# A change to a kernel

A Trainium2 kernel in Tile for eight cores. Each change is traced through the code before it is run; then its result is given, and at the end why.

## The inputs

From the reference program:

~~~python
kernel_name = 'mk_adj_resnorm_d2_adj_r2_fb0e44'
_drawn_inputs = setup_float32
def setup_float32(seed: int=0):
    np.random.seed(seed)
    _w = jnp.asarray
    def _rec_inputs():
        import jax
        import jax.numpy as jnp
        _gk = jax.random.key(0)
        x = -0.0002928 + 1 * jax.random.normal(jax.random.fold_in(_gk, 1), (32, 256, 256), jnp.float32)
        _w = (1.0 + jnp.arange(256, dtype=jnp.float32)) ** (-0.5)
        _w = _w / _w.mean()
        _pij = jnp.clip(0.015625 * _w[:, None] * _w[None, :], 0.0, 1.0)
        _a = jax.random.uniform(jax.random.fold_in(_gk, 2), (32, 256, 256)) < _pij
        _a = jnp.logical_or(_a, jnp.swapaxes(_a, -1, -2))
        _a = jnp.logical_or(_a, jnp.eye(256, dtype=bool))
        _af = _a.astype(jnp.float32)
        _af = _af * jax.random.uniform(jax.random.fold_in(_gk, 3), (32, 256, 256), jnp.float32, 0.05, 1)
        adj = _af
        return (x, adj)
    x, adj = _rec_inputs()
    def _L0_gnn_setup():
        import jax, jax.numpy as jnp
        import numpy as np
        B, N, DIN, DOUT, K = (4, 1024, 256, 256, 3)
        key = jax.random.key(0)
        ks = jax.random.split(key, 8)
        X = jax.random.normal(ks[0], (B, N, DIN), dtype=jnp.float32)
        A = jax.random.uniform(ks[1], (B, N, N), dtype=jnp.float32)
        Wv = jax.random.normal(ks[2], (DIN, DOUT), dtype=jnp.float32) * 0.02
        bv = jax.random.normal(ks[3], (DOUT,), dtype=jnp.float32) * 0.02
        aw = jax.random.normal(ks[4], (2 * DOUT, 1), dtype=jnp.float32) * 0.05
        ab = jax.random.normal(ks[5], (1,), dtype=jnp.float32) * 0.05
        Wk = jax.random.normal(ks[6], (K, DIN, DOUT), dtype=jnp.float32) * 0.02
        bk = jax.random.normal(ks[7], (K, DOUT), dtype=jnp.float32) * 0.02
        return {'X': X, 'A': A, 'Wv': Wv, 'bv': bv, 'aw': aw, 'ab': ab, 'Wk': Wk, 'bk': bk}
    _L0_gnn_all = _L0_gnn_setup()
    _L0_gnn_in = {k: v for k, v in _L0_gnn_all.items() if k in ('Wv', 'bv', 'aw', 'ab', 'Wk', 'bk')}
    del _L0_gnn_all
    def _L1_gnn_setup():
        import jax, jax.numpy as jnp
        import numpy as np
        EPS = 1e-06
        key = jax.random.key(0)
        k1, k2, k3 = jax.random.split(key, 3)
        B, N, F, O = (8, 2048, 256, 256)
        x = jax.random.normal(k1, (B, N, F), dtype=jnp.float32)
        adj = jax.random.uniform(k2, (B, N, N), dtype=jnp.float32)
        W = jax.random.normal(k3, (O, 2 * F), dtype=jnp.float32) * (1.0 / np.sqrt(2 * F))
        return {'x': x, 'adj': adj, 'W': W}
    _L1_gnn_all = _L1_gnn_setup()
    _L1_gnn_in = {k: v for k, v in _L1_gnn_all.items() if k in ('W',)}
    del _L1_gnn_all
    return {'x': x, 'adj': adj, 'L0_gnn_Wv': _L0_gnn_in['Wv'], 'L0_gnn_bv': _L0_gnn_in['bv'], 'L0_gnn_aw': _L0_gnn_in['aw'], 'L0_gnn_ab': _L0_gnn_in['ab'], 'L0_gnn_Wk': _L0_gnn_in['Wk'], 'L0_gnn_bk': _L0_gnn_in['bk'], 'L1_gnn_W': _L1_gnn_in['W']}
def setup_float32(seed=0):
    import zlib
    import numpy as np
    out = dict(_drawn_inputs(seed))
    spreads = {}
    factors = {'L0_gnn_Wv': 3.249, 'L0_gnn_bv': 8.0, 'L0_gnn_aw': 3.373}
    for name, (base, spread) in spreads.items():
        noise = np.random.default_rng([zlib.crc32(name.encode()), seed]).standard_normal(out[name].shape)
        drawn = base * np.exp(spread * noise) if base else spread * noise
        out[name] = jnp.asarray(drawn.astype(out[name].dtype))
    for name, factor in factors.items():
        out[name] = (out[name] * factor).astype(out[name].dtype)
    return out
def setup_inputs():
    return {k: jnp.asarray(v).astype(jnp.bfloat16) for k, v in setup_float32(0).items()}
~~~

## The kernel

This version passes the check below.

~~~python
from concourse import bass, mybir
from concourse.libnrt import PhysicalAddress, logical_to_physical_core_id
from concourse.replica_groups import get_dma_mask_from_physical
BF = mybir.dt.bfloat16
F32 = mybir.dt.float32
ACT = mybir.ActivationFunctionType
ALU = mybir.AluOpType
G = 4
N = 256
D = 256
def input_shard_spec():
    b = (("core_a", "core_b", "hbm"), None, None)
    return {"x": b, "adj": b}
def setup(nc, cp, wp, ps, ins, st):
    ident = cp.tile([128, 128], BF, name="ident")
    nc.gpsimd.memset(ident[:], 0.0)
    nc.gpsimd.affine_select(
        out=ident[:], in_=ident[:], compare_op=ALU.not_equal, fill=1.0, base=0,
        pattern=[[-1, 128]], channel_multiplier=1,
    )
    ones = cp.tile([128, 128], BF, name="ones")
    nc.vector.memset(ones[:], 1.0)
    mhalf = cp.tile([128, 2], F32, name="mhalf")
    nc.gpsimd.memset(mhalf[:], -0.5)
    wv = cp.tile([128, 2, 256], BF, name="wv")
    awb = cp.tile([128, 2, 256], BF, name="awb")
    bvb = cp.tile([128, 256], BF, name="bvb")
    abb = cp.tile([128, 1], BF, name="abb")
    wk = cp.tile([128, 3, 2, 256], BF, name="wk")
    bk = cp.tile([3, 256], BF, name="bk")
    w1 = cp.tile([128, 2, 512], BF, name="w1")
    nc.sync.dma_start(out=wv[:], in_=ins["L0_gnn_Wv"].rearrange("(k p) o -> p k o", p=128))
    aw = ins["L0_gnn_aw"].rearrange("(h o) one -> one h o", h=2)
    nc.gpsimd.dma_start(out=awb[:], in_=aw.broadcast_to([128, 2, 256]))
    nc.gpsimd.dma_start(out=bvb[:], in_=ins["L0_gnn_bv"].rearrange("(one o) -> one o", one=1).broadcast_to([128, 256]))
    nc.gpsimd.dma_start(out=abb[:], in_=ins["L0_gnn_ab"].rearrange("(one o) -> one o", one=1).broadcast_to([128, 1]))
    nc.scalar.dma_start(out=wk[:], in_=ins["L0_gnn_Wk"].rearrange("n (k p) o -> p n k o", p=128))
    nc.gpsimd.dma_start(out=bk[:], in_=ins["L0_gnn_bk"][:, :])
    nc.scalar.dma_start(out=w1[:], in_=ins["L1_gnn_W"].rearrange("(k p) f -> p k f", p=128))
    junk = cp.tile([128, 256], F32, name="junk")
    wa = cp.tile([128, 2, 2], F32, name="wa")
    for h in range(2):
        for k in range(2):
            nc.vector.tensor_tensor_reduce(
                out=junk[:], in0=wv[:, k, :], in1=awb[:, h, :], scale=1.0, scalar=0.0,
                op0=ALU.mult, op1=ALU.add, accum_out=wa[:, k, h:h + 1])
    wsj = cp.tile([128, 2, 1], BF, name="wsj")
    nc.vector.tensor_copy(out=wsj[:], in_=wa[:, :, 0:1])
    wsi = cp.tile([128, 2, 128], BF, name="wsi")
    for k in range(2):
        nc.vector.tensor_scalar(out=wsi[:, k, :], in0=ones[:], scalar1=wa[:, k, 1:2], scalar2=None, op0=ALU.mult)
    aws = cp.tile([128, 256], F32, name="aws")
    nc.vector.tensor_tensor(out=aws[:], in0=awb[:, 0, :], in1=awb[:, 1, :], op=ALU.add)
    c0 = cp.tile([128, 1], F32, name="c0")
    nc.vector.tensor_tensor_reduce(out=junk[:], in0=bvb[:], in1=aws[:], scale=1.0, scalar=0.0,
                                   op0=ALU.mult, op1=ALU.add, accum_out=c0[:])
    cc = cp.tile([128, 1], F32, name="cc")
    nc.vector.tensor_tensor(out=cc[:], in0=c0[:], in1=abb[:], op=ALU.add)
    wt = cp.tile([128, 2, 2, 256], BF, name="wt")
    for h in range(2):
        tp = ps.tile([128, 1024], BF, name="tp", tag="ps")
        for k in range(2):
            for o in range(2):
                nc.tensor.transpose(tp[:, k * 256 + o * 128:k * 256 + o * 128 + 128],
                                    w1[:, o, h * 256 + k * 128:h * 256 + k * 128 + 128], ident[:])
        nc.vector.tensor_copy(out=wt[:, h, :, :], in_=tp[:, 0:512].rearrange("p (k o) -> p k o", k=2))
    st.update(ident=ident, ones=ones, mhalf=mhalf, wk=wk, bk=bk, wt=wt, wsj=wsj, wsi=wsi, cc=cc)
def rstd(nc, wp, st, acc, eps, name):
    v = wp.tile([128, 2], F32, name=name + "v", tag=name + "v")
    if isinstance(eps, float):
        nc.gpsimd.tensor_scalar(out=v[:], in0=acc[:], scalar1=1.0 / D, scalar2=eps, op0=ALU.mult, op1=ALU.add)
    else:
        nc.vector.scalar_tensor_tensor(out=v[:], in0=acc[:], scalar=1.0 / D, in1=eps[:], op0=ALU.mult, op1=ALU.add)
    r = wp.tile([128, 2], F32, name=name, tag=name)
    nc.gpsimd.tensor_tensor(out=r[:], in0=v[:], in1=st["mhalf"][:], op=ALU.pow)
    return r
def graph(nc, wp, ps, st, x, a, out):
    ident, ones, wk, bk, wt = (st[k] for k in ("ident", "ones", "wk", "bk", "wt"))
    def T(shape, dt, name):
        return wp.tile(shape, dt, name=name, tag=name)
    def P(name, dt=F32):
        return ps.tile([128, 512 if dt == F32 else 1024], dt, name=name, tag="ps")
    mm = nc.tensor.matmul
    tp = P("tp", BF)
    for src, base in ((x, 0), (a, 512)):
        for k in range(2):
            for t in range(2):
                nc.tensor.transpose(tp[:, base + k * 256 + t * 128:base + k * 256 + t * 128 + 128],
                                    src[:, t, k * 128:k * 128 + 128], ident[:])
    xat = T([128, 2, 2, 256], BF, "xat")
    nc.vector.tensor_copy(out=xat[:], in_=tp[:].rearrange("p (m k o) -> p m k o", m=2, k=2))
    xt, at = xat[:, 0], xat[:, 1]
    pe = P("pe")
    for k in range(2):
        mm(pe[:, 0:256], lhsT=st["wsi"][:, k, :], rhs=xt[:, k, :], start=k == 0, stop=k == 1)
    for t in range(2):
        for k in range(2):
            mm(pe[:, 256 + t:257 + t], lhsT=xt[:, k, t * 128:t * 128 + 128], rhs=st["wsj"][:, k, :], start=k == 0, stop=k == 1)
    for t in range(2):
        for k in range(2):
            mm(pe[:, 258 + t:259 + t], lhsT=at[:, k, t * 128:t * 128 + 128], rhs=ones[:, 0:1], start=k == 0, stop=k == 1)
    sj = T([128, 2], F32, "sj")
    nc.vector.tensor_scalar(out=sj[:], in0=pe[:, 256:258], scalar1=st["cc"][:], scalar2=None, op0=ALU.add)
    dg = T([128, 2], F32, "dg")
    nc.vector.tensor_scalar(out=dg[:], in0=pe[:, 258:260], scalar1=1e-6, scalar2=None, op0=ALU.max)
    ed = T([128, 2], F32, "ed")
    nc.vector.scalar_tensor_tensor(out=ed[:], in0=dg[:], scalar=1e-5, in1=dg[:], op0=ALU.mult, op1=ALU.mult)
    s2 = T([128, 2], F32, "s2")
    nc.vector.tensor_scalar(out=s2[:], in0=sj[:], scalar1=0.2, scalar2=None, op0=ALU.mult)
    e1 = T([128, 2, 256], BF, "e1")
    e2 = T([128, 2, 256], BF, "e2")
    for t in range(2):
        nc.scalar.activation(out=e1[:, t, :], in_=pe[:, 0:256], func=ACT.Exp, bias=sj[:, t:t + 1], scale=1.0)
        nc.scalar.activation(out=e2[:, t, :], in_=pe[:, 0:256], func=ACT.Exp, bias=s2[:, t:t + 1], scale=0.2)
    ex = T([128, 2, 256], BF, "ex")
    nc.vector.tensor_tensor(out=ex[:], in0=e1[:], in1=e2[:], op=ALU.max)
    al = T([128, 2, 256], BF, "al")
    nc.vector.tensor_tensor(out=al[:], in0=ex[:], in1=at, op=ALU.mult)
    pr = P("pr")
    for t in range(2):
        for k in range(2):
            mm(pr[:, 256 + t:257 + t], lhsT=al[:, k, t * 128:t * 128 + 128], rhs=ones[:, 0:1], start=k == 0, stop=k == 1)
    sp = T([128, 2], F32, "sp")
    nc.vector.tensor_scalar(out=sp[:], in0=pr[:, 256:258], scalar1=1e-12, scalar2=None, op0=ALU.add)
    rs = T([128, 2], F32, "rs")
    nc.vector.reciprocal(out=rs[:], in_=sp[:])
    dr = T([128, 2, 128], BF, "dr")
    for t in range(2):
        nc.vector.tensor_scalar(out=dr[:, t, :], in0=ident[:], scalar1=rs[:, t:t + 1], scalar2=None, op0=ALU.mult)
    mm(pr[:, 0:256], lhsT=ones[:], rhs=dr[:].rearrange("p t i -> p (t i)"), start=True, stop=True)
    tt = T([128, 2, 256], BF, "tt")
    nc.vector.tensor_tensor(out=tt[:], in0=al[:], in1=pr[:, 0:256].rearrange("p (one i) -> p one i", one=1).broadcast_to([128, 2, 256]), op=ALU.mult)
    p1 = P("p1")
    for f in range(2):
        for k in range(2):
            mm(p1[:, f * 256:f * 256 + 256], lhsT=x[:, k, f * 128:f * 128 + 128], rhs=tt[:, k, :], start=k == 0, stop=k == 1)
    r1 = T([128, 2, 256], BF, "r1")
    nc.scalar.copy(out=r1[:], in_=p1[:].rearrange("p (f i) -> p f i", f=2))
    pu = P("pu")
    for t in range(2):
        for k in range(2):
            mm(pu[:, t * 256:t * 256 + 256], lhsT=xt[:, k, t * 128:t * 128 + 128], rhs=wk[:, 1, k, :], start=k == 0, stop=False)
        for k in range(2):
            mm(pu[:, t * 256:t * 256 + 256], lhsT=r1[:, k, t * 128:t * 128 + 128], rhs=wk[:, 2, k, :], start=False, stop=k == 1)
    u = T([128, 2, 256], BF, "u")
    nc.scalar.copy(out=u[:], in_=pu[:].rearrange("p (f i) -> p f i", f=2))
    ph = P("ph")
    for t in range(2):
        o = ph[:, t * 256:t * 256 + 256]
        for k in range(2):
            mm(o, lhsT=xt[:, k, t * 128:t * 128 + 128], rhs=wk[:, 0, k, :], start=k == 0, stop=False)
        mm(o, lhsT=ones[0:3, :], rhs=bk[:], start=False, stop=False)
        for k in range(2):
            mm(o, lhsT=tt[:, k, t * 128:t * 128 + 128], rhs=u[:, k, :], start=False, stop=k == 1)
    def norm_stats(p, res, name):
        z = T([128, 2, 256], BF, name + "z")
        sm = T([128, 2], F32, name + "s")
        for t in range(2):
            nc.vector.scalar_tensor_tensor(out=z[:, t, :], in0=p[:, t * 256:t * 256 + 256], scalar=0.0, in1=res[:, t, :],
                                           op0=ALU.max, op1=ALU.add, accum_out=sm[:, t:t + 1])
        nm = T([128, 2], F32, name + "m")
        nc.vector.tensor_scalar(out=nm[:], in0=sm[:], scalar1=-1.0 / D, scalar2=None, op0=ALU.mult)
        jk = T([128, 256], BF, name + "j")
        va = T([128, 2], F32, name + "q")
        for t in range(2):
            nc.scalar.activation(out=jk[:], in_=z[:, t, :], func=ACT.Square, bias=nm[:, t:t + 1], scale=1.0, accum_out=va[:, t:t + 1])
        return z, nm, va
    z, nm, va = norm_stats(ph, x, "a")
    rz = rstd(nc, wp, st, va, 1e-5, "rz")
    x1 = T([128, 2, 256], BF, "x1")
    xd = T([128, 2, 256], BF, "xd")
    rd = T([128, 2], F32, "rd")
    nc.vector.tensor_tensor(out=rd[:], in0=rz[:], in1=dg[:], op=ALU.mult)
    for t in range(2):
        nc.vector.tensor_scalar(out=xd[:, t, :], in0=z[:, t, :], scalar1=nm[:, t:t + 1], scalar2=rd[:, t:t + 1], op0=ALU.add, op1=ALU.mult)
        nc.vector.tensor_scalar(out=x1[:, t, :], in0=z[:, t, :], scalar1=nm[:, t:t + 1], scalar2=rz[:, t:t + 1], op0=ALU.add, op1=ALU.mult)
    pq = P("pq", BF)
    for k in range(2):
        for t in range(2):
            nc.tensor.transpose(pq[:, k * 256 + t * 128:k * 256 + t * 128 + 128], xd[:, t, k * 128:k * 128 + 128], ident[:])
    xdt = T([128, 2, 256], BF, "xdt")
    nc.scalar.copy(out=xdt[:], in_=pq[:, 0:512].rearrange("p (f i) -> p f i", f=2))
    p2 = P("p2")
    for f in range(2):
        for k in range(2):
            mm(p2[:, f * 256:f * 256 + 256], lhsT=x1[:, k, f * 128:f * 128 + 128], rhs=at[:, k, :], start=k == 0, stop=k == 1)
    ax = T([128, 2, 256], BF, "ax")
    nc.scalar.copy(out=ax[:], in_=p2[:].rearrange("p (f i) -> p f i", f=2))
    po = P("po")
    for t in range(2):
        o = po[:, t * 256:t * 256 + 256]
        for k in range(2):
            mm(o, lhsT=xdt[:, k, t * 128:t * 128 + 128], rhs=wt[:, 0, k, :], start=k == 0, stop=False)
        for k in range(2):
            mm(o, lhsT=ax[:, k, t * 128:t * 128 + 128], rhs=wt[:, 1, k, :], start=False, stop=k == 1)
    y, nm2, va2 = norm_stats(po, xd, "b")
    ry = rstd(nc, wp, st, va2, ed, "ry")
    for t in range(2):
        nc.vector.tensor_scalar(out=out[:, t, :], in0=y[:, t, :], scalar1=nm2[:, t:t + 1], scalar2=ry[:, t:t + 1], op0=ALU.add, op1=ALU.mult)
def kernel(tc, ins, outs):
    nc = tc.nc
    out = outs[0]
    with tc.sbuf_pool(name="const", bufs=1) as cp, tc.sbuf_pool(name="work", bufs=2) as wp, \
            tc.psum_pool(name="ps", bufs=8) as ps:
        xs, As = [], []
        for g in range(G):
            x = cp.tile([128, 2, 256], BF, name=f"x{g}")
            a = cp.tile([128, 2, 256], BF, name=f"a{g}")
            nc.sync.dma_start(out=x[:], in_=ins["x"][g].rearrange("(t p) d -> p t d", p=128))
            nc.sync.dma_start(out=a[:], in_=ins["adj"][g].rearrange("(t p) d -> p t d", p=128))
            xs.append(x)
            As.append(a)
        st = {}
        setup(nc, cp, wp, ps, ins, st)
        every = [cp.tile([128, 8, 2, 256], BF, name=f"ev{g}") for g in range(G)]
        with tc.collective(replica_groups=[list(range(8))], shared_outs=[e[:] for e in every], sems=G) as cc:
            for g in range(G):
                graph(nc, wp, ps, st, xs[g], As[g], every[g][:, 0])
                gather(tc, cc, cc.sems[g], every[g], out.rearrange("(r g) (t p) d -> g p r t d", r=8, p=128)[g])
def route(arm):
    node = arm.node_id_4
    first = arm.logical - arm.logical % 8
    phys = [logical_to_physical_core_id(first + r, node) for r in range(8)]
    masks = [get_dma_mask_from_physical(p, phys[0]) for p in phys]
    return arm.logical % 8, PhysicalAddress.from_phys(phys[0], node), masks
def gather(tc, cc, sem, every, out):
    nc = tc.nc
    for arm in tc.SwitchCoreId([mybir.EngineType.Pool, mybir.EngineType.SP], n=128):
        me, pa, masks = route(arm)
        if me == 0:
            cc.wait_entry_barrier(synchronizes=[every[:, 1]])
            cc.wait_inc(sem, sum(m.bit_count() for m in masks[1:]), acquire=[every[:]])
            for t in range(2):
                nc.sync.dma_start(out=out[:, :, t, :], in_=every[:, :, t, :])
        else:
            cc.remote_dma(every[:, me], every[:, 0], remote_sem=sem, pid=pa.pnc, routing_id=pa.rid, dma_engine_mask=masks[me])
~~~

## The check

Each version is built for the chip and then run in the instruction-level simulator with its race detector on. The run must end, and the outputs must be finite and agree with the reference within bounds. A version can fail by a data race, a semaphore race, a deadlock, NaN or inf, wrong values, a read of memory that it has not written, or a refusal by the build. The simulator fills memory that was never written with NaN and refuses most reads of bytes that still belong to an earlier tile. Tile gives a tile its slot at its first write; tiles of one tag take their slots in the order in which the code first writes them, while other ready work may be reordered; a deadlock over slots is found when the kernel is built.

## Change 1, to the kernel above

~~~diff
--- before.py
+++ after.py
@@ -5,230 +5,376 @@
 F32 = mybir.dt.float32
 ACT = mybir.ActivationFunctionType
 ALU = mybir.AluOpType
+ENG = mybir.EngineType
 G = 4
 N = 256
 D = 256
+HOP = 130
+STAGGER = 2500
 def input_shard_spec():
     b = (("core_a", "core_b", "hbm"), None, None)
     return {"x": b, "adj": b}
-def setup(nc, cp, wp, ps, ins, st):
-    ident = cp.tile([128, 128], BF, name="ident")
+class Plan:
+    def __init__(self):
+        self.ops = []
+        self.writer, self.readers, self.avail = {}, {}, {}
+    def add(self, g, eng, dur, fn, reads=(), writes=()):
+        i = len(self.ops)
+        deps, t0 = set(), 0
+        for r in reads:
+            if r in self.writer:
+                deps.add(self.writer[r])
+            t0 = max(t0, self.avail.get(r, 0))
+        for w in writes:
+            deps.update(self.readers.get(w, ()))
+            if w in self.writer:
+                deps.add(self.writer[w])
+        for r in reads:
+            self.readers.setdefault(r, []).append(i)
+        for w in writes:
+            self.writer[w] = i
+            self.readers[w] = []
+        deps.discard(i)
+        self.ops.append((g, eng, dur, fn, sorted(deps), t0))
+    def run(self):
+        ops = self.ops
+        n = len(ops)
+        tail = [0] * n
+        succ = [[] for _ in range(n)]
+        for i, o in enumerate(ops):
+            for d in o[4]:
+                succ[d].append(i)
+        for i in reversed(range(n)):
+            o = ops[i]
+            tail[i] = o[2] + max([tail[s] + (HOP if ops[s][1] != o[1] else 0) for s in succ[i]], default=0)
+        left = [len(o[4]) for o in ops]
+        ready = [o[5] for o in ops]
+        free = {}
+        cand = [i for i in range(n) if not left[i]]
+        done = 0
+        while cand:
+            best = None
+            for i in cand:
+                g, eng = ops[i][0], ops[i][1]
+                s = max(free.get(eng, 0), ready[i])
+                key = (s, -(tail[i] - g * STAGGER))
+                if best is None or key < best[0]:
+                    best = (key, i)
+            i = best[1]
+            cand.remove(i)
+            g, eng, dur, fn, _, _ = ops[i]
+            s = best[0][0]
+            free[eng] = s + dur
+            fn()
+            for j in succ[i]:
+                ready[j] = max(ready[j], s + dur + (HOP if ops[j][1] != eng else 0))
+                left[j] -= 1
+                if not left[j]:
+                    cand.append(j)
+            done = max(done, s + dur)
+        return done
+def kernel_ops(nc, plan, cp, ps, st, xs, As, outs):
+    add = plan.add
+    P_, A_, V_, L_ = "pe", "act", "dve", "pool"
+    mm = nc.tensor.matmul
+    ident, ones, mhalf, wk, bkp, wt, wsj, wsi, cc = (
+        st[k] for k in ("ident", "ones", "mhalf", "wk", "bkp", "wt", "wsj", "wsi", "cc"))
+    wv, awb, bvb, abb, w1 = (st[k] for k in ("wv", "awb", "bvb", "abb", "w1"))
+    def MM(n):
+        return int(n * 0.5)
+    junk = cp.tile([128, 256], F32, name="junk")
+    wa = cp.tile([128, 2, 2], F32, name="wa")
+    for h in (1, 0):
+        for k in range(2):
+            add(-2, V_, 335, lambda h=h, k=k: nc.vector.tensor_tensor_reduce(
+                out=junk[:], in0=wv[:, k, :], in1=awb[:, h, :], scale=1.0, scalar=0.0,
+                op0=ALU.mult, op1=ALU.add, accum_out=wa[:, k, h:h + 1]), ["wv", "awb"], [f"wa{h}{k}"])
+    for k in range(2):
+        add(-2, V_, 160, lambda k=k: nc.vector.tensor_scalar(
+            out=wsi[:, k, :], in0=ones[:], scalar1=wa[:, k, 1:2], scalar2=None, op0=ALU.mult),
+            [f"wa1{k}", "ones"], [f"wsi{k}"])
+    add(-2, V_, 75, lambda: nc.vector.tensor_copy(out=wsj[:], in_=wa[:, :, 0:1]), ["wa00", "wa01"], ["wsj"])
+    aws = cp.tile([128, 256], F32, name="aws")
+    c0 = cp.tile([128, 1], F32, name="c0")
+    add(-2, L_, 550, lambda: nc.gpsimd.tensor_tensor(out=aws[:], in0=awb[:, 0, :], in1=awb[:, 1, :], op=ALU.add), ["awb"], ["aws"])
+    add(-2, V_, 335, lambda: nc.vector.tensor_tensor_reduce(
+        out=junk[:], in0=bvb[:], in1=aws[:], scale=1.0, scalar=0.0,
+        op0=ALU.mult, op1=ALU.add, accum_out=c0[:]), ["bvb", "aws"], ["c0"])
+    add(-2, V_, 75, lambda: nc.vector.tensor_tensor(out=cc[:], in0=c0[:], in1=abb[:], op=ALU.add), ["c0", "abb"], ["cc"])
+    slot = [0] * G
+    def bank(g, dt=F32):
+        s = slot[g] % 2
+        slot[g] += 1
+        return ps.tile([128, 512 if dt == F32 else 1024], dt, name=f"b{g}{s}", tag=f"b{g}{s}"), f"b{g}{s}"
+    def weights_t(g):
+        for h in range(2):
+            box = {}
+            s = slot[g] % 2
+            slot[g] += 1
+            key = f"b{g}{s}"
+            def tr(h=h, s=s, box=box):
+                box["t"] = ps.tile([128, 1024], BF, name=f"b{g}{s}", tag=f"b{g}{s}")
+                for k in range(2):
+                    for o in range(2):
+                        nc.tensor.transpose(box["t"][:, k * 256 + o * 128:k * 256 + o * 128 + 128],
+                                            w1[:, o, h * 256 + k * 128:h * 256 + k * 128 + 128], ident[:])
+            add(g, P_, MM(512), tr, ["w1", "ident"], [key])
+            add(g, V_, 331, lambda h=h, box=box: nc.vector.tensor_copy(
+                out=wt[:, h, :, :], in_=box["t"][:, 0:512].rearrange("p (k o) -> p k o", k=2)), [key], [f"wt{h}"])
+    def graph(g, x, a, out):
+        nx, na = f"x{g}", f"a{g}"
+        def T(shape, dt, name):
+            return cp.tile(shape, dt, name=f"{name}_{g}")
+        def K(s):
+            return f"{s}_{g}"
+        def alloc(dt=F32):
+            s = slot[g] % 2
+            slot[g] += 1
+            box = []
+            def get():
+                if not box:
+                    box.append(ps.tile([128, 512 if dt == F32 else 1024], dt, name=f"b{g}{s}", tag=f"b{g}{s}"))
+                return box[0]
+            return get, f"b{g}{s}"
+        tp, ktp = alloc(BF)
+        def transp(src, base):
+            for k in range(2):
+                for t in range(2):
+                    nc.tensor.transpose(tp()[:, base + k * 256 + t * 128:base + k * 256 + t * 128 + 128],
+                                        src[:, t, k * 128:k * 128 + 128], ident[:])
+        add(g, P_, MM(512), lambda: transp(x, 0), [nx, "ident"], [ktp])
+        add(g, P_, MM(512), lambda: transp(a, 512), [na, "ident"], [ktp])
+        xat = T([128, 2, 2, 256], BF, "xat")
+        add(g, V_, 598, lambda: nc.vector.tensor_copy(out=xat[:], in_=tp()[:].rearrange("p (m k o) -> p m k o", m=2, k=2)),
+            [ktp], [K("xat")])
+        xt, at = xat[:, 0], xat[:, 1]
+        pe, kpe = alloc()
+        def fpe():
+            for k in range(2):
+                mm(pe()[:, 0:256], lhsT=wsi[:, k, :], rhs=xt[:, k, :], start=k == 0, stop=k == 1)
+            for t in range(2):
+                for k in range(2):
+                    mm(pe()[:, 256 + t:257 + t], lhsT=xt[:, k, t * 128:t * 128 + 128], rhs=wsj[:, k, :], start=k == 0, stop=k == 1)
+            for t in range(2):
+                for k in range(2):
+                    mm(pe()[:, 258 + t:259 + t], lhsT=at[:, k, t * 128:t * 128 + 128], rhs=ones[:, 0:1], start=k == 0, stop=k == 1)
+        add(g, P_, MM(512) + 216, fpe, [K("xat"), "wsi0", "wsi1", "wsj", "ones"], [kpe])
+        sj = T([128, 2], F32, "sj")
+        dg = T([128, 2], F32, "dg")
+        ed = T([128, 2], F32, "ed")
+        s2 = T([128, 2], F32, "s2")
+        add(g, V_, 75, lambda: nc.vector.tensor_scalar(out=sj[:], in0=pe()[:, 256:258], scalar1=cc[:], scalar2=None, op0=ALU.add),
+            [kpe, "cc"], [K("sj")])
+        add(g, V_, 75, lambda: nc.vector.tensor_scalar(out=s2[:], in0=sj[:], scalar1=0.2, scalar2=None, op0=ALU.mult),
+            [K("sj")], [K("s2")])
+        add(g, V_, 75, lambda: nc.vector.tensor_scalar(out=dg[:], in0=pe()[:, 258:260], scalar1=1e-6, scalar2=None, op0=ALU.max),
+            [kpe], [K("dg")])
+        add(g, V_, 75, lambda: nc.vector.scalar_tensor_tensor(out=ed[:], in0=dg[:], scalar=1e-5, in1=dg[:], op0=ALU.mult, op1=ALU.mult),
+            [K("dg")], [K("ed")])
+        e1 = T([128, 2, 256], BF, "e1")
+        e2 = T([128, 2, 256], BF, "e2")
+        for t in range(2):
+            add(g, A_, 358, lambda t=t: nc.scalar.activation(out=e1[:, t, :], in_=pe()[:, 0:256], func=ACT.Exp, bias=sj[:, t:t + 1], scale=1.0),
+                [kpe, K("sj")], [K(f"e1{t}")])
+            add(g, A_, 358, lambda t=t: nc.scalar.activation(out=e2[:, t, :], in_=pe()[:, 0:256], func=ACT.Exp, bias=s2[:, t:t + 1], scale=0.2),
+                [kpe, K("s2")], [K(f"e2{t}")])
+        ex = T([128, 2, 256], BF, "ex")
+        add(g, V_, 335, lambda: nc.vector.tensor_tensor(out=ex[:], in0=e1[:], in1=e2[:], op=ALU.max),
+            [K("e10"), K("e11"), K("e20"), K("e21")], [K("ex")])
+        al = T([128, 2, 256], BF, "al")
+        add(g, V_, 335, lambda: nc.vector.tensor_tensor(out=al[:], in0=ex[:], in1=at, op=ALU.mult), [K("ex"), K("xat")], [K("al")])
+        pr, kpr = alloc()
+        def fs():
+            for t in range(2):
+                for k in range(2):
+                    mm(pr()[:, 256 + t:257 + t], lhsT=al[:, k, t * 128:t * 128 + 128], rhs=ones[:, 0:1], start=k == 0, stop=k == 1)
+        add(g, P_, 108, fs, [K("al"), "ones"], [kpr])
+        sp = T([128, 2], F32, "sp")
+        rs = T([128, 2], F32, "rs")
+        dr = T([128, 2, 128], BF, "dr")
+        add(g, V_, 75, lambda: nc.vector.tensor_scalar(out=sp[:], in0=pr()[:, 256:258], scalar1=1e-12, scalar2=None, op0=ALU.add),
+            [kpr], [K("sp")])
+        add(g, V_, 85, lambda: nc.vector.reciprocal(out=rs[:], in_=sp[:]), [K("sp")], [K("rs")])
+        for t in range(2):
+            add(g, V_, 160, lambda t=t: nc.vector.tensor_scalar(out=dr[:, t, :], in0=ident[:], scalar1=rs[:, t:t + 1], scalar2=None, op0=ALU.mult),
+                [K("rs"), "ident"], [K(f"dr{t}")])
+        add(g, P_, MM(256), lambda: mm(pr()[:, 0:256], lhsT=ones[:], rhs=dr[:].rearrange("p t i -> p (t i)"), start=True, stop=True),
+            [K("dr0"), K("dr1")], [kpr])
+        tt = T([128, 2, 256], BF, "tt")
+        add(g, V_, 602, lambda: nc.vector.tensor_tensor(
+            out=tt[:], in0=al[:], in1=pr()[:, 0:256].rearrange("p (one i) -> p one i", one=1).broadcast_to([128, 2, 256]), op=ALU.mult),
+            [kpr, K("al")], [K("tt")])
+        p1, kp1 = alloc()
+        def fp1(f):
+            for k in range(2):
+                mm(p1()[:, f * 256:f * 256 + 256], lhsT=x[:, k, f * 128:f * 128 + 128], rhs=tt[:, k, :], start=k == 0, stop=k == 1)
+        for f in range(2):
+            add(g, P_, MM(512), lambda f=f: fp1(f), [K("tt"), nx], [kp1])
+        r1 = T([128, 2, 256], BF, "r1")
+        add(g, A_, 478, lambda: nc.scalar.copy(out=r1[:], in_=p1()[:].rearrange("p (f i) -> p f i", f=2)), [kp1], [K("r1")])
+        pu, kpu = alloc()
+        def proj(p, lhs, w, t, start, stop):
+            for k in range(2):
+                mm(p()[:, t * 256:t * 256 + 256], lhsT=lhs[:, k, t * 128:t * 128 + 128], rhs=w[:, k, :],
+                   start=start and k == 0, stop=stop and k == 1)
+        def fpu(t):
+            proj(pu, xt, wk[:, 1], t, True, False)
+            proj(pu, r1, wk[:, 2], t, False, True)
+        for t in range(2):
+            add(g, P_, MM(1024), lambda t=t: fpu(t), [K("xat"), K("r1"), "wk1", "wk2"], [kpu])
+        u = T([128, 2, 256], BF, "u")
+        add(g, A_, 478, lambda: nc.scalar.copy(out=u[:], in_=pu()[:].rearrange("p (f i) -> p f i", f=2)), [kpu], [K("u")])
+        ph, kph = alloc()
+        def fph(t):
+            o = ph()[:, t * 256:t * 256 + 256]
+            proj(ph, xt, wk[:, 0], t, True, False)
+            mm(o, lhsT=ones[:], rhs=bkp[:], start=False, stop=False)
+            proj(ph, tt, u, t, False, True)
+        for t in range(2):
+            add(g, P_, MM(1280), lambda t=t: fph(t), [K("xat"), K("tt"), K("u"), "wk0", "bkp"], [kph])
+        def norm_stats(p, kp, res, kres, c):
+            z = T([128, 2, 256], BF, c + "z")
+            sm = T([128, 2], F32, c + "s")
+            nm = T([128, 2], F32, c + "m")
+            jk = T([128, 2, 256], BF, c + "j")
+            va = T([128, 2], F32, c + "q")
+            for t in range(2):
+                add(g, V_, 335, lambda t=t: nc.vector.scalar_tensor_tensor(
+                    out=z[:, t, :], in0=p()[:, t * 256:t * 256 + 256], scalar=0.0, in1=res[:, t, :],
+                    op0=ALU.max, op1=ALU.add, accum_out=sm[:, t:t + 1]), [kp] + kres, [K(c + f"z{t}")])
+            add(g, V_, 75, lambda: nc.vector.tensor_scalar(out=nm[:], in0=sm[:], scalar1=-1.0 / D, scalar2=None, op0=ALU.mult),
+                [K(c + "z0"), K(c + "z1")], [K(c + "nm")])
+            for t in range(2):
+                add(g, A_, 492, lambda t=t: nc.scalar.activation(
+                    out=jk[:, t, :], in_=z[:, t, :], func=ACT.Square, bias=nm[:, t:t + 1], scale=1.0, accum_out=va[:, t:t + 1]),
+                    [K(c + f"z{t}"), K(c + "nm")], [K(c + f"va{t}")])
+            return z, nm, va
+        def rstd(va, c, eps):
+            v = T([128, 2], F32, c + "v")
+            r = T([128, 2], F32, c + "r")
+            kva = [K(c + "va0"), K(c + "va1")]
+            if isinstance(eps, float):
+                add(g, V_, 75, lambda: nc.vector.tensor_scalar(out=v[:], in0=va[:], scalar1=1.0 / D, scalar2=eps, op0=ALU.mult, op1=ALU.add),
+                    kva, [K(c + "v")])
+            else:
+                add(g, V_, 75, lambda: nc.vector.scalar_tensor_tensor(out=v[:], in0=va[:], scalar=1.0 / D, in1=eps[:], op0=ALU.mult, op1=ALU.add),
+                    kva + [K("ed")], [K(c + "v")])
+            add(g, L_, 664, lambda: nc.gpsimd.tensor_tensor(out=r[:], in0=v[:], in1=mhalf[:], op=ALU.pow), [K(c + "v"), "mhalf"], [K(c + "r")])
+            return r
+        z, nm, va = norm_stats(ph, kph, x, [nx], "a")
+        rz = rstd(va, "a", 1e-5)
+        x1 = T([128, 2, 256], BF, "x1")
+        xd = T([128, 2, 256], BF, "xd")
+        for t in range(2):
+            add(g, V_, 256, lambda t=t: nc.vector.tensor_scalar(out=x1[:, t, :], in0=z[:, t, :], scalar1=nm[:, t:t + 1], scalar2=rz[:, t:t + 1], op0=ALU.add, op1=ALU.mult),
+                [K(f"az{t}"), K("ar"), K("anm")], [K(f"x1{t}")])
+        rd = T([128, 2], F32, "rd")
+        add(g, V_, 75, lambda: nc.vector.tensor_tensor(out=rd[:], in0=rz[:], in1=dg[:], op=ALU.mult), [K("ar"), K("dg")], [K("rd")])
+        for t in range(2):
+            add(g, L_, 455, lambda t=t: nc.gpsimd.tensor_scalar(out=xd[:, t, :], in0=z[:, t, :], scalar1=nm[:, t:t + 1], scalar2=rd[:, t:t + 1], op0=ALU.add, op1=ALU.mult),
+                [K(f"az{t}"), K("rd"), K("anm")], [K(f"xd{t}")])
+        p2, kp2 = alloc()
+        pq, kpq = alloc(BF)
+        def fp2(f):
+            for k in range(2):
+                mm(p2()[:, f * 256:f * 256 + 256], lhsT=x1[:, k, f * 128:f * 128 + 128], rhs=at[:, k, :], start=k == 0, stop=k == 1)
+        for f in range(2):
+            add(g, P_, MM(512), lambda f=f: fp2(f), [K("x10"), K("x11"), K("xat")], [kp2])
+        ax = T([128, 2, 256], BF, "ax")
+        add(g, A_, 478, lambda: nc.scalar.copy(out=ax[:], in_=p2()[:].rearrange("p (f i) -> p f i", f=2)), [kp2], [K("ax")])
+        def fpq(t):
+            for k in range(2):
+                nc.tensor.transpose(pq()[:, k * 256 + t * 128:k * 256 + t * 128 + 128], xd[:, t, k * 128:k * 128 + 128], ident[:])
+        for t in range(2):
+            add(g, P_, MM(256), lambda t=t: fpq(t), [K(f"xd{t}"), "ident"], [kpq])
+        xdt = T([128, 2, 256], BF, "xdt")
+        add(g, A_, 478, lambda: nc.scalar.copy(out=xdt[:], in_=pq()[:, 0:512].rearrange("p (f i) -> p f i", f=2)), [kpq], [K("xdt")])
+        po, kpo = alloc()
+        def fpo(t):
+            proj(po, ax, wt[:, 1], t, True, False)
+            proj(po, xdt, wt[:, 0], t, False, True)
+        for t in range(2):
+            add(g, P_, MM(1024), lambda t=t: fpo(t), [K("xdt"), K("ax"), "wt0", "wt1"], [kpo])
+        y, nm2, va2 = norm_stats(po, kpo, xd, [K("xd0"), K("xd1")], "b")
+        ry = rstd(va2, "b", ed)
+        for t in range(2):
+            add(g, V_, 256, lambda t=t: nc.vector.tensor_scalar(out=out[:, t, :], in0=y[:, t, :], scalar1=nm2[:, t:t + 1], scalar2=ry[:, t:t + 1], op0=ALU.add, op1=ALU.mult),
+                [K(f"bz{t}"), K("br"), K("bnm")], [K(f"o{t}")])
+    weights_t(G - 1)
+    for g in range(G):
+        graph(g, xs[g], As[g], outs[g])
+def kernel(tc, ins, outs):
+    nc = tc.nc
+    out = outs[0].rearrange("(r g) (t p) d -> g p r t d", r=8, p=128)
+    with tc.sbuf_pool(name="const", bufs=1) as cp, tc.psum_pool(name="ps", bufs=1) as ps:
+        every = [cp.tile([128, 8, 2, 256], BF, name=f"ev{g}") for g in range(G)]
+        xs = [cp.tile([128, 2, 256], BF, name=f"x{g}") for g in range(G)]
+        As = [cp.tile([128, 2, 256], BF, name=f"a{g}") for g in range(G)]
+        st = {k: cp.tile(s, d, name=k) for k, s, d in (
+            ("ident", [128, 128], BF), ("ones", [128, 128], BF), ("mhalf", [128, 2], F32),
+            ("wv", [128, 2, 256], BF), ("awb", [128, 2, 256], BF), ("bvb", [128, 256], BF), ("abb", [128, 1], BF),
+            ("wk", [128, 3, 2, 256], BF), ("bkp", [128, 256], BF), ("w1", [128, 2, 512], BF),
+            ("wt", [128, 2, 2, 256], BF), ("wsj", [128, 2, 1], BF), ("wsi", [128, 2, 128], BF), ("cc", [128, 1], F32))}
+        engs = {ENG.PE, ENG.Activation, ENG.DVE, ENG.Pool, ENG.SP}
+        with tc.collective(replica_groups=[list(range(8))], shared_outs=[e[:] for e in every], sems=G) as cc, \
+                tc.manual_schedule(engines=engs):
+            plan = Plan()
+            load(nc, plan, ins, st, xs, As)
+            kernel_ops(nc, plan, cp, ps, st, xs, As, [e[:, 0] for e in every])
+            for g in range(G):
+                plan.add(g, "pool", 1000, lambda g=g: gather(tc, cc, cc.sems[g], every[g], out[g], g == 0), [f"o0_{g}", f"o1_{g}"], [])
+            print("plan", plan.run())
+def load(nc, plan, ins, st, xs, As):
+    nc.vector.memset(st["ones"][:], 1.0)
+    nc.vector.memset(st["bkp"][:], 0.0)
+    ident = st["ident"]
     nc.gpsimd.memset(ident[:], 0.0)
     nc.gpsimd.affine_select(
         out=ident[:], in_=ident[:], compare_op=ALU.not_equal, fill=1.0, base=0,
         pattern=[[-1, 128]], channel_multiplier=1,
     )
-    ones = cp.tile([128, 128], BF, name="ones")
-    nc.vector.memset(ones[:], 1.0)
-    mhalf = cp.tile([128, 2], F32, name="mhalf")
-    nc.gpsimd.memset(mhalf[:], -0.5)
-    wv = cp.tile([128, 2, 256], BF, name="wv")
-    awb = cp.tile([128, 2, 256], BF, name="awb")
-    bvb = cp.tile([128, 256], BF, name="bvb")
-    abb = cp.tile([128, 1], BF, name="abb")
-    wk = cp.tile([128, 3, 2, 256], BF, name="wk")
-    bk = cp.tile([3, 256], BF, name="bk")
-    w1 = cp.tile([128, 2, 512], BF, name="w1")
-    nc.sync.dma_start(out=wv[:], in_=ins["L0_gnn_Wv"].rearrange("(k p) o -> p k o", p=128))
+    nc.gpsimd.memset(st["mhalf"][:], -0.5)
+    t = [2300]
+    def dma(eng, names, out, in_):
+        eng.dma_start(out=out, in_=in_)
+        for n in names:
+            plan.avail[n] = t[0]
+        t[0] += 380
+    def row(ap):
+        return ap.rearrange("(one o) -> one o", one=1)
+    def rows(ap):
+        return ap.rearrange("(t p) d -> p t d", p=128)
+    def xa(g):
+        dma(nc.sync, [f"x{g}"], xs[g][:], rows(ins["x"][g]))
+        dma(nc.sync, [f"a{g}"], As[g][:], rows(ins["adj"][g]))
     aw = ins["L0_gnn_aw"].rearrange("(h o) one -> one h o", h=2)
-    nc.gpsimd.dma_start(out=awb[:], in_=aw.broadcast_to([128, 2, 256]))
-    nc.gpsimd.dma_start(out=bvb[:], in_=ins["L0_gnn_bv"].rearrange("(one o) -> one o", one=1).broadcast_to([128, 256]))
-    nc.gpsimd.dma_start(out=abb[:], in_=ins["L0_gnn_ab"].rearrange("(one o) -> one o", one=1).broadcast_to([128, 1]))
-    nc.scalar.dma_start(out=wk[:], in_=ins["L0_gnn_Wk"].rearrange("n (k p) o -> p n k o", p=128))
-    nc.gpsimd.dma_start(out=bk[:], in_=ins["L0_gnn_bk"][:, :])
-    nc.scalar.dma_start(out=w1[:], in_=ins["L1_gnn_W"].rearrange("(k p) f -> p k f", p=128))
-    junk = cp.tile([128, 256], F32, name="junk")
-    wa = cp.tile([128, 2, 2], F32, name="wa")
-    for h in range(2):
-        for k in range(2):
-            nc.vector.tensor_tensor_reduce(
-                out=junk[:], in0=wv[:, k, :], in1=awb[:, h, :], scale=1.0, scalar=0.0,
-                op0=ALU.mult, op1=ALU.add, accum_out=wa[:, k, h:h + 1])
-    wsj = cp.tile([128, 2, 1], BF, name="wsj")
-    nc.vector.tensor_copy(out=wsj[:], in_=wa[:, :, 0:1])
-    wsi = cp.tile([128, 2, 128], BF, name="wsi")
-    for k in range(2):
-        nc.vector.tensor_scalar(out=wsi[:, k, :], in0=ones[:], scalar1=wa[:, k, 1:2], scalar2=None, op0=ALU.mult)
-    aws = cp.tile([128, 256], F32, name="aws")
-    nc.vector.tensor_tensor(out=aws[:], in0=awb[:, 0, :], in1=awb[:, 1, :], op=ALU.add)
-    c0 = cp.tile([128, 1], F32, name="c0")
-    nc.vector.tensor_tensor_reduce(out=junk[:], in0=bvb[:], in1=aws[:], scale=1.0, scalar=0.0,
-                                   op0=ALU.mult, op1=ALU.add, accum_out=c0[:])
-    cc = cp.tile([128, 1], F32, name="cc")
-    nc.vector.tensor_tensor(out=cc[:], in0=c0[:], in1=abb[:], op=ALU.add)
-    wt = cp.tile([128, 2, 2, 256], BF, name="wt")
-    for h in range(2):
-        tp = ps.tile([128, 1024], BF, name="tp", tag="ps")
-        for k in range(2):
-            for o in range(2):
-                nc.tensor.transpose(tp[:, k * 256 + o * 128:k * 256 + o * 128 + 128],
-                                    w1[:, o, h * 256 + k * 128:h * 256 + k * 128 + 128], ident[:])
-        nc.vector.tensor_copy(out=wt[:, h, :, :], in_=tp[:, 0:512].rearrange("p (k o) -> p k o", k=2))
-    st.update(ident=ident, ones=ones, mhalf=mhalf, wk=wk, bk=bk, wt=wt, wsj=wsj, wsi=wsi, cc=cc)
-def rstd(nc, wp, st, acc, eps, name):
-    v = wp.tile([128, 2], F32, name=name + "v", tag=name + "v")
-    if isinstance(eps, float):
-        nc.gpsimd.tensor_scalar(out=v[:], in0=acc[:], scalar1=1.0 / D, scalar2=eps, op0=ALU.mult, op1=ALU.add)
-    else:
-        nc.vector.scalar_tensor_tensor(out=v[:], in0=acc[:], scalar=1.0 / D, in1=eps[:], op0=ALU.mult, op1=ALU.add)
-    r = wp.tile([128, 2], F32, name=name, tag=name)
-    nc.gpsimd.tensor_tensor(out=r[:], in0=v[:], in1=st["mhalf"][:], op=ALU.pow)
-    return r
-def graph(nc, wp, ps, st, x, a, out):
-    ident, ones, wk, bk, wt = (st[k] for k in ("ident", "ones", "wk", "bk", "wt"))
-    def T(shape, dt, name):
-        return wp.tile(shape, dt, name=name, tag=name)
-    def P(name, dt=F32):
-        return ps.tile([128, 512 if dt == F32 else 1024], dt, name=name, tag="ps")
-    mm = nc.tensor.matmul
-    tp = P("tp", BF)
-    for src, base in ((x, 0), (a, 512)):
-        for k in range(2):
-            for t in range(2):
-                nc.tensor.transpose(tp[:, base + k * 256 + t * 128:base + k * 256 + t * 128 + 128],
-                                    src[:, t, k * 128:k * 128 + 128], ident[:])
-    xat = T([128, 2, 2, 256], BF, "xat")
-    nc.vector.tensor_copy(out=xat[:], in_=tp[:].rearrange("p (m k o) -> p m k o", m=2, k=2))
-    xt, at = xat[:, 0], xat[:, 1]
-    pe = P("pe")
-    for k in range(2):
-        mm(pe[:, 0:256], lhsT=st["wsi"][:, k, :], rhs=xt[:, k, :], start=k == 0, stop=k == 1)
-    for t in range(2):
-        for k in range(2):
-            mm(pe[:, 256 + t:257 + t], lhsT=xt[:, k, t * 128:t * 128 + 128], rhs=st["wsj"][:, k, :], start=k == 0, stop=k == 1)
-    for t in range(2):
-        for k in range(2):
-            mm(pe[:, 258 + t:259 + t], lhsT=at[:, k, t * 128:t * 128 + 128], rhs=ones[:, 0:1], start=k == 0, stop=k == 1)
-    sj = T([128, 2], F32, "sj")
-    nc.vector.tensor_scalar(out=sj[:], in0=pe[:, 256:258], scalar1=st["cc"][:], scalar2=None, op0=ALU.add)
-    dg = T([128, 2], F32, "dg")
-    nc.vector.tensor_scalar(out=dg[:], in0=pe[:, 258:260], scalar1=1e-6, scalar2=None, op0=ALU.max)
-    ed = T([128, 2], F32, "ed")
-    nc.vector.scalar_tensor_tensor(out=ed[:], in0=dg[:], scalar=1e-5, in1=dg[:], op0=ALU.mult, op1=ALU.mult)
-    s2 = T([128, 2], F32, "s2")
-    nc.vector.tensor_scalar(out=s2[:], in0=sj[:], scalar1=0.2, scalar2=None, op0=ALU.mult)
-    e1 = T([128, 2, 256], BF, "e1")
-    e2 = T([128, 2, 256], BF, "e2")
-    for t in range(2):
-        nc.scalar.activation(out=e1[:, t, :], in_=pe[:, 0:256], func=ACT.Exp, bias=sj[:, t:t + 1], scale=1.0)
-        nc.scalar.activation(out=e2[:, t, :], in_=pe[:, 0:256], func=ACT.Exp, bias=s2[:, t:t + 1], scale=0.2)
-    ex = T([128, 2, 256], BF, "ex")
-    nc.vector.tensor_tensor(out=ex[:], in0=e1[:], in1=e2[:], op=ALU.max)
-    al = T([128, 2, 256], BF, "al")
-    nc.vector.tensor_tensor(out=al[:], in0=ex[:], in1=at, op=ALU.mult)
-    pr = P("pr")
-    for t in range(2):
-        for k in range(2):
-            mm(pr[:, 256 + t:257 + t], lhsT=al[:, k, t * 128:t * 128 + 128], rhs=ones[:, 0:1], start=k == 0, stop=k == 1)
-    sp = T([128, 2], F32, "sp")
-    nc.vector.tensor_scalar(out=sp[:], in0=pr[:, 256:258], scalar1=1e-12, scalar2=None, op0=ALU.add)
-    rs = T([128, 2], F32, "rs")
-    nc.vector.reciprocal(out=rs[:], in_=sp[:])
-    dr = T([128, 2, 128], BF, "dr")
-    for t in range(2):
-        nc.vector.tensor_scalar(out=dr[:, t, :], in0=ident[:], scalar1=rs[:, t:t + 1], scalar2=None, op0=ALU.mult)
-    mm(pr[:, 0:256], lhsT=ones[:], rhs=dr[:].rearrange("p t i -> p (t i)"), start=True, stop=True)
-    tt = T([128, 2, 256], BF, "tt")
-    nc.vector.tensor_tensor(out=tt[:], in0=al[:], in1=pr[:, 0:256].rearrange("p (one i) -> p one i", one=1).broadcast_to([128, 2, 256]), op=ALU.mult)
-    p1 = P("p1")
-    for f in range(2):
-        for k in range(2):
-            mm(p1[:, f * 256:f * 256 + 256], lhsT=x[:, k, f * 128:f * 128 + 128], rhs=tt[:, k, :], start=k == 0, stop=k == 1)
-    r1 = T([128, 2, 256], BF, "r1")
-    nc.scalar.copy(out=r1[:], in_=p1[:].rearrange("p (f i) -> p f i", f=2))
-    pu = P("pu")
-    for t in range(2):
-        for k in range(2):
-            mm(pu[:, t * 256:t * 256 + 256], lhsT=xt[:, k, t * 128:t * 128 + 128], rhs=wk[:, 1, k, :], start=k == 0, stop=False)
-        for k in range(2):
-            mm(pu[:, t * 256:t * 256 + 256], lhsT=r1[:, k, t * 128:t * 128 + 128], rhs=wk[:, 2, k, :], start=False, stop=k == 1)
-    u = T([128, 2, 256], BF, "u")
-    nc.scalar.copy(out=u[:], in_=pu[:].rearrange("p (f i) -> p f i", f=2))
-    ph = P("ph")
-    for t in range(2):
-        o = ph[:, t * 256:t * 256 + 256]
-        for k in range(2):
-            mm(o, lhsT=xt[:, k, t * 128:t * 128 + 128], rhs=wk[:, 0, k, :], start=k == 0, stop=False)
-        mm(o, lhsT=ones[0:3, :], rhs=bk[:], start=False, stop=False)
-        for k in range(2):
-            mm(o, lhsT=tt[:, k, t * 128:t * 128 + 128], rhs=u[:, k, :], start=False, stop=k == 1)
-    def norm_stats(p, res, name):
-        z = T([128, 2, 256], BF, name + "z")
-        sm = T([128, 2], F32, name + "s")
-        for t in range(2):
-            nc.vector.scalar_tensor_tensor(out=z[:, t, :], in0=p[:, t * 256:t * 256 + 256], scalar=0.0, in1=res[:, t, :],
-                                           op0=ALU.max, op1=ALU.add, accum_out=sm[:, t:t + 1])
-        nm = T([128, 2], F32, name + "m")
-        nc.vector.tensor_scalar(out=nm[:], in0=sm[:], scalar1=-1.0 / D, scalar2=None, op0=ALU.mult)
-        jk = T([128, 256], BF, name + "j")
-        va = T([128, 2], F32, name + "q")
-        for t in range(2):
-            nc.scalar.activation(out=jk[:], in_=z[:, t, :], func=ACT.Square, bias=nm[:, t:t + 1], scale=1.0, accum_out=va[:, t:t + 1])
-        return z, nm, va
-    z, nm, va = norm_stats(ph, x, "a")
-    rz = rstd(nc, wp, st, va, 1e-5, "rz")
-    x1 = T([128, 2, 256], BF, "x1")
-    xd = T([128, 2, 256], BF, "xd")
-    rd = T([128, 2], F32, "rd")
-    nc.vector.tensor_tensor(out=rd[:], in0=rz[:], in1=dg[:], op=ALU.mult)
-    for t in range(2):
-        nc.vector.tensor_scalar(out=xd[:, t, :], in0=z[:, t, :], scalar1=nm[:, t:t + 1], scalar2=rd[:, t:t + 1], op0=ALU.add, op1=ALU.mult)
-        nc.vector.tensor_scalar(out=x1[:, t, :], in0=z[:, t, :], scalar1=nm[:, t:t + 1], scalar2=rz[:, t:t + 1], op0=ALU.add, op1=ALU.mult)
-    pq = P("pq", BF)
-    for k in range(2):
-        for t in range(2):
-            nc.tensor.transpose(pq[:, k * 256 + t * 128:k * 256 + t * 128 + 128], xd[:, t, k * 128:k * 128 + 128], ident[:])
-    xdt = T([128, 2, 256], BF, "xdt")
-    nc.scalar.copy(out=xdt[:], in_=pq[:, 0:512].rearrange("p (f i) -> p f i", f=2))
-    p2 = P("p2")
-    for f in range(2):
-        for k in range(2):
-            mm(p2[:, f * 256:f * 256 + 256], lhsT=x1[:, k, f * 128:f * 128 + 128], rhs=at[:, k, :], start=k == 0, stop=k == 1)
-    ax = T([128, 2, 256], BF, "ax")
-    nc.scalar.copy(out=ax[:], in_=p2[:].rearrange("p (f i) -> p f i", f=2))
-    po = P("po")
-    for t in range(2):
-        o = po[:, t * 256:t * 256 + 256]
-        for k in range(2):
-            mm(o, lhsT=xdt[:, k, t * 128:t * 128 + 128], rhs=wt[:, 0, k, :], start=k == 0, stop=False)
-        for k in range(2):
-            mm(o, lhsT=ax[:, k, t * 128:t * 128 + 128], rhs=wt[:, 1, k, :], start=False, stop=k == 1)
-    y, nm2, va2 = norm_stats(po, xd, "b")
-    ry = rstd(nc, wp, st, va2, ed, "ry")
-    for t in range(2):
-        nc.vector.tensor_scalar(out=out[:, t, :], in0=y[:, t, :], scalar1=nm2[:, t:t + 1], scalar2=ry[:, t:t + 1], op0=ALU.add, op1=ALU.mult)
-def kernel(tc, ins, outs):
-    nc = tc.nc
-    out = outs[0]
-    with tc.sbuf_pool(name="const", bufs=1) as cp, tc.sbuf_pool(name="work", bufs=2) as wp, \
-            tc.psum_pool(name="ps", bufs=8) as ps:
-        xs, As = [], []
-        for g in range(G):
-            x = cp.tile([128, 2, 256], BF, name=f"x{g}")
-            a = cp.tile([128, 2, 256], BF, name=f"a{g}")
-            nc.sync.dma_start(out=x[:], in_=ins["x"][g].rearrange("(t p) d -> p t d", p=128))
-            nc.sync.dma_start(out=a[:], in_=ins["adj"][g].rearrange("(t p) d -> p t d", p=128))
-            xs.append(x)
-            As.append(a)
-        st = {}
-        setup(nc, cp, wp, ps, ins, st)
-        every = [cp.tile([128, 8, 2, 256], BF, name=f"ev{g}") for g in range(G)]
-        with tc.collective(replica_groups=[list(range(8))], shared_outs=[e[:] for e in every], sems=G) as cc:
-            for g in range(G):
-                graph(nc, wp, ps, st, xs[g], As[g], every[g][:, 0])
-                gather(tc, cc, cc.sems[g], every[g], out.rearrange("(r g) (t p) d -> g p r t d", r=8, p=128)[g])
+    wk = ins["L0_gnn_Wk"]
+    dma(nc.sync, ["wv"], st["wv"][:], rows(ins["L0_gnn_Wv"]))
+    dma(nc.scalar, ["awb"], st["awb"][:], aw.broadcast_to([128, 2, 256]))
+    xa(0)
+    dma(nc.scalar, ["bvb"], st["bvb"][:], row(ins["L0_gnn_bv"]).broadcast_to([128, 256]))
+    dma(nc.scalar, ["abb"], st["abb"][:], row(ins["L0_gnn_ab"]).broadcast_to([128, 1]))
+    xa(1)
+    for k in (1, 2):
+        dma(nc.sync, [f"wk{k}"], st["wk"][:, k], rows(wk[k]))
+    xa(2)
+    dma(nc.gpsimd, ["bkp"], st["bkp"][0:3, :], ins["L0_gnn_bk"][:, :])
+    dma(nc.sync, ["wk0"], st["wk"][:, 0], rows(wk[0]))
+    xa(3)
+    dma(nc.sync, ["w1"], st["w1"][:], rows(ins["L1_gnn_W"]))
 def route(arm):
     node = arm.node_id_4
     first = arm.logical - arm.logical % 8
     phys = [logical_to_physical_core_id(first + r, node) for r in range(8)]
     masks = [get_dma_mask_from_physical(p, phys[0]) for p in phys]
     return arm.logical % 8, PhysicalAddress.from_phys(phys[0], node), masks
-def gather(tc, cc, sem, every, out):
+def gather(tc, cc, sem, every, out, first):
     nc = tc.nc
-    for arm in tc.SwitchCoreId([mybir.EngineType.Pool, mybir.EngineType.SP], n=128):
+    for arm in tc.SwitchCoreId([ENG.Pool, ENG.SP], n=128):
         me, pa, masks = route(arm)
         if me == 0:
-            cc.wait_entry_barrier(synchronizes=[every[:, 1]])
+            if first:
+                cc.wait_entry_barrier(synchronizes=[every[:, 1]])
             cc.wait_inc(sem, sum(m.bit_count() for m in masks[1:]), acquire=[every[:]])
             for t in range(2):
                 nc.sync.dma_start(out=out[:, :, t, :], in_=every[:, :, t, :])
~~~

### Trace

1. The diff in order.
 - Header: adds `ENG`, `HOP`, `STAGGER` and class `Plan`, a list scheduler run while the kernel is built. It touches no memory.
 - `kernel_ops`: setup arithmetic, `weights_t` and `graph` become closures with string keys. PSUM tags become `b{g}{s}`, and work tiles become one per graph in `cp`.
 - Engine moves: `aws` and `xd` go to gpsimd, the first `v` goes to vector.
 - `kernel`: `bufs=1` PSUM, all constants allocated up front, `tc.manual_schedule`, and `gather` queued as a plan op.
 - `load`: `bk` becomes `bkp` of 128 rows; `wk` is loaded in three parts.
 - `gather`: the entry barrier runs only when `first`.

2. PSUM space. Tags are `b00, b01, ... b31`: 4 graphs x 2 tags x 1 buffer = 8. Each tile is `512` F32 or `1024` BF, 2048 bytes, so one bank. The total is 8 of 8 banks, and no other PSUM tag remains.

3. Slot order within a graph. `slot[g]` alternates as closures are declared: tp 0, pe 1, pr 0, p1 1, pu 0, ph 1, p2 0, pq 1, po 0. Can a new tile's first write be emitted while an old reader is not yet emitted?
 - pr writes key `b00`, so `deps.update(self.readers.get(w, ()))` takes the xat copy.
 - p1 on `b01` takes sj, dg and four exponentials, all listed with `kpe`.
 - pu takes tt; ph takes the r1 copy; p2 takes the u copy; pq takes `az0`, `az1`; po takes the ax copy.
 Each old accessor therefore runs its `fn()` before the new tile's write. `get()` creates the tile once and returns it from `box`, so later halves reuse it.

4. Graph 3 shares its banks with `weights_t(G - 1)`: h=0 takes `b30`, h=1 takes `b31`, then graph 3's tp takes `b30` after the `wt0` copy. pe takes `b31` after `wt1`. No cycle: those need only w1 and ident. The slot chain is acyclic because every dependency points to a smaller index.

5. Accumulation bits. The Trainium skill's PSUM page says a starting matmul clears bits over the whole bank, so two open groups would break each other. Are halves interleaved? `fph(0)` holds xt (start), bkp, tt (stop) in one closure; `fph(1)` writes the same key and depends on it. fpu and fpo likewise close a half inside one closure, and fp1 and fp2 close an f per closure. In pr, the column sums at 256:258 are read by sp before the ones matmul, which is a later writer of `kpr`. Clearing removes bits, not data, and each group is complete. No partial sum is lost.

6. Is every read covered by a key, so that no `fn()` precedes its producer?
 - wsi reads `wa[:, k, 1:2]` with key `wa1k`; wsj reads h=0 with `wa00, wa01`.
 - cc reads c0 and abb; sj reads cc.
 - s2 feeds e2; ed feeds the second v through `K("ed")`; rd reads `ar` and `dg`.
 - xd reads `az{t}`, `rd`, `anm`; norm b reads `xd0`, `xd1`.
 - fph lists xat, tt, u, wk0, bkp; fpo lists both wt halves.
 - The final scale reads `bz{t}`, `br`, `bnm`, and writes `o{t}`, which gather reads.
 Keys without a writer (such as ident, ones, x, a, w1) belong to `load`, called before `plan.run()`. `junk` has no key, but its writers are all on vector and its contents are never read.

7. Name collisions: keys `x1` (input) and `x10_1` differ. Tiles `ax_0`, `az_0`, `as_0`, `bv_0` and constants `bvb`, `awb`, `aws` stay distinct. `cc` in `kernel` is the collective, while `kernel_ops` takes `st["cc"]`, so the objects are not confused.

8. Bias: `st["bkp"]` is set to 0 on 128 rows, then the DMA writes rows 0:3. `lhsT=ones[:]`, `rhs=bkp[:]` sums 128 rows, of which 125 are zero: the same sum as three rows. The DMA overlaps the memset and comes later in program order, so Tile orders them. No unwritten row is read.

9. Loads. `rows(wk[k])` is [128, 2, 256] into `st["wk"][:, k]` for k = 1, 2, 0: all three are written. `rows` of L1 W gives [128, 2, 512]. The broadcasts move to the scalar queue without a cast, transpose or accumulate, so hardware descriptor generation suits them.

10. Pool operands: aws, xd, r, v and mhalf all lie in SBUF. The skill forbids PSUM to GpSimd; the first `v` reads va, an SBUF accumulator. xd takes two F32 [128,1] scalars of one dtype. Nothing is illegal by engine.

11. PSUM collisions: may dg on vector and e1 on scalar read one bank at once? The plan has no edge between those readers. Tile orders same-bank accesses of two engines by its own tracker, and `manual_schedule` is given engines rather than a request to drop dependency tracking. Its body is not printed; the printed compute ops show no hand-written semaphores, so the order of emission is what it fixes.

12. Space: `every` 4 x 8 KiB = 32; per-graph tiles about 18 KiB x 4 = 72 or a little more; inputs 8; constants about 15. Roughly 130 KiB, far below the limit.

13. Gather on core 0. Formerly each of four calls waited for the entry barrier; now only g == 0 does. Could g = 1 read early? `cc.wait_inc(sem, ..., acquire=[every[:]])` remains for every g, with its own `cc.sems[g]`, and both output DMAs follow it. Could gather 1 be emitted before gather 0? Graph 0's inputs come first and its rank is favoured by `g * STAGGER`; and even otherwise the data wait is per g. Senders never called the barrier before or after the change. Core 0 passes peers' entry once, and no later clear of the semaphores is printed. Whether the builder demands a barrier per tile is not shown.

14. Stall risk: core 0's Pool or SP may block in gather 0 until all seven senders finish graph 0. Senders wait for nothing that core 0 computes after entry, and all input loads were issued before the plan ran. The block ends. Each `every[g][:, 0]` is written before its gather by keys `o0`, `o1`.

15. Weighing: the emission order respects producers, banks are reused only after their readers, and values are unchanged up to rounding order. The riskiest new access is core 0's read of `every[1..3]` without a fresh entry barrier; `cc.wait_inc(..., acquire=[every[:]])` closes it. The remaining doubt is that barrier's unseen bookkeeping and manual scheduling around the switch. The forecast is a pass.

Verdict before the run: it passes the check (chance of passing: 75 in 100).

### Result

The version passed the check.

## Why change 1 passed

A near version read memory that it had not written, or went out of bounds:

~~~text
concourse.bass_interp.WorkerFailure: Worker process crashed during simulation: 1 (exit code 1), 2 (exit code 1), 3 (exit code 1), 4 (exit code 1), 5 (exit code 1), 6 (exit code 1), 7 (exit code 1), 8 (exit code 1)
Worker 1 raised RuntimeError: Attempt to read data for sbuf tensor wt_122 (id: 28) accessed memory that's uninitialized
(The other workers' errors are in this exception's `raised`, and on stderr.)
~~~

From that version to this one:

~~~diff
--- before.py
+++ after.py
@@ -301,7 +301,6 @@
             add(g, V_, 256, lambda t=t: nc.vector.tensor_scalar(out=out[:, t, :], in0=y[:, t, :], scalar1=nm2[:, t:t + 1], scalar2=ry[:, t:t + 1], op0=ALU.add, op1=ALU.mult),
                 [K(f"bz{t}"), K("br"), K("bnm")], [K(f"o{t}")])
+    weights_t(G - 1)
     for g in range(G):
-        if g == G - 1:
-            weights_t(g)
         graph(g, xs[g], As[g], outs[g])
 def kernel(tc, ins, outs):
~~~

The place most easily broken is the order in which ops are declared to `Plan`. The code's rule is in `add`: a read gets an edge only through `if r in self.writer`, so the producer must already have been added. A key with no earlier writer is taken as available, with start time `self.avail.get(r, 0)`, which is 0 for `wt0` and `wt1`.

In the passing version `weights_t(G - 1)` stands before `for g in range(G)`. Both copies into `wt` are therefore registered before any `fpo`, whose reads list `"wt0", "wt1"`, and all four graphs get both edges.

The near version called `weights_t(g)` only at `g == G - 1`, after graphs 0, 1 and 2 had been added. Their `fpo` ops got no edge to the copies. The copies, added later as writers, instead collected those `fpo` ops through `deps.update(self.readers.get(w, ()))`. So `run()` had to emit the reads of graphs 0 to 2 first, on every schedule its priorities allow. The simulator then meets a read before any write, and its message says so: `sbuf tensor wt_122` "accessed memory that's uninitialized". The message names the tensor but not the instruction; only `fpo` reads `wt`, and graph 3's `fpo` has edges to the copies, so the reader is an `fpo` matmul of one of the first three graphs.

Slots do not decide it: both versions advance `slot[3]` twice before graph 3.

On a chip. No chip run of this version is shown, and a pass in the simulator leaves that open.

The trace in hindsight. The forecast was right. Step 6 came closest: it lists "fpo lists both wt halves" and asks whether a `fn()` can precede its producer. It never checks that the producer is added before the reader, which is what `weights_t(G - 1)` ahead of the loop secures.

Step 14 is false of Pool in "Pool or SP may block": `cc.wait_inc` by default executes nothing and holds no engine. Core 0's later accesses to `every[g]`, here the `nc.sync` output DMAs, wait, so the wait for the senders falls on SP.

Step 12's "constants about 15" recounts to about 13 KiB, leaving ample space.

Steps 11 and 13 rested partly on unprinted builder behaviour: `manual_schedule` and the single entry barrier. The pass shows that neither fails the check.

To carry over. When a kernel is rewritten to queue closures in a build-time planner that finds dependencies by key, check that each shared key's writer is added before its first reader, since a late writer gives that reader no edge and may itself be ordered after it.
